# Transformer decoder layer with Toeplitz mixing, cross-attention and routed experts

A Trainium2 kernel in raw Bass, and a series of changes to it. Each change is traced through the code, then its result is given.

The kernel runs eight batches through a software pipeline: each `iteration(it, f, m, d, n)` does the first stage of batch `it`, the attention stages of batch `it - 1` and the gated feed-forward of batch `it - 2`, and prepares batch `it + 1`. The sync engine issues the loads and stores, the tensor engine multiplies fp16 high and low parts in three passes, and the scalar, vector and Pool engines evacuate, split and normalise. `Banks` rotates the uses of `turned`, `score` and `rows` over two PSUM banks each and counts ready and taken uses, the skipped ones included. `wide` holds in turn the query-key product, the mix, the queries and the output sums. Ordering between engines comes from counted semaphores; for those held in a `Signal`, `Signal.at` gives the value for each batch.

## The inputs

The reference program's inputs, by name, type and shape:

~~~text
x: float32 [8, 512, 256]
ctx_1024: float32 [8, 512, 256]
L0_attn_W_A: float32 [16, 256]
L0_attn_W_V: float32 [256, 256]
L0_attn_W_O: float32 [256, 256]
L0_attn_b_O: float32 [256]
L0_xattn_WK: float32 [256, 256]
L0_xattn_WV: float32 [256, 256]
L0_xattn_WQ: float32 [256, 256]
L0_ffn_router_w: float32 [256, 16]
L0_ffn_wg_r: float32 [16, 256, 64]
L0_ffn_wu_r: float32 [16, 256, 64]
L0_ffn_wd_r: float32 [16, 64, 256]
L0_ffn_wg_s: float32 [2, 256, 128]
L0_ffn_wu_s: float32 [2, 256, 128]
L0_ffn_wd_s: float32 [2, 128, 256]
~~~

## The kernel

This version passes the check below. Parts that the changes do not touch are left out, as marked.

~~~python
from contextlib import ExitStack
import concourse.bass as bass
from concourse import mybir
P = 128
ALU = mybir.AluOpType
ACT = mybir.ActivationFunctionType
AX = mybir.AxisListType
F32 = mybir.dt.float32
F16 = mybir.dt.float16
BF16 = mybir.dt.bfloat16
U32 = mybir.dt.uint32
I32 = mybir.dt.int32
B, S, E = 8, 512, 256
H, D = 16, 16
NE, MR = 16, 64
C = S // P
K2 = E // P
NSH = 2
PAIRS = NE * MR // P
MID = NSH + PAIRS
PAD = P
ZROW = PAD + S
EPS = 1e-5
NEG = -1e30
SLOTS = 3
X_H = 256.0
X_W = 64.0
X_Z = 4096.0
X_V = 16.0
X_MIX = 64.0
X_QK = 1024.0
X_Q = 256.0
X_VX = 16.0
X_P = 4096.0
X_MID = 16.0
TURNED = ["mix.0", "mix.1", "combT", "h2.0", "h2.1", "pt0", "pt1", "pt2", "pt3", "h3.0", "h3.1", "h1.0", "h1.1", "none"]
SCORE = ["z", "g0", "g1", "s0", "s1", "g2", "s2", "g3", "s3", "g4", "g5", "g6", "g7", "g8", "g9", "none"]
ROWS = (["logit", "v0", "v2", "x0", "o0", "o2", "x2", "u0", "u1", "u2", "u3", "p0", "u4", "p1", "u5", "p2"]
        + ["u6", "p3", "u7", "u8", "u9", "none"])
class Signal:
    def __init__(self, sem, per_round, before=0):
        self.sem, self.per_round, self.before = sem, per_round, before
    def at(self, n, count):
        return n * self.per_round + (count + self.before)
class Banks:
    def __init__(self, order, banks, ready, taken):
        assert len(order) % 2 == 0
        self.order, self.banks = order, banks
        self.reached = {}
        n = len(order)
        self.ready, self.taken = Signal(ready, n, n), Signal(taken, n, n)
    def bank(self, use):
        return self.banks[self.order.index(use) % 2]
    def is_ready(self, it, use):
        return self.ready.at(it, self.order.index(use) + 1)
    def was_ready(self, it, use):
        return self.ready.at(it, self.order.index(use) + 1 - len(self.order))
    def is_taken(self, it, use):
        return self.taken.at(it, self.order.index(use) + 1)
    def is_free(self, it, use):
        return self.taken.at(it, self.order.index(use) - 1)
    def reach(self, eng, signal, it, use=None):
        key = (id(eng), signal is self.ready)
        at = self.reached.get(key, 0)
        to = len(self.order) if use is None else self.order.index(use)
        if to > at:
            eng.wait_ge(signal.sem, signal.at(it, at))
            eng.sem_inc(signal.sem, to - at)
        self.reached[key] = 0 if use is None else to + 1
    def fill(self, pe, it, use):
        self.reach(pe, self.ready, it, use)
        pe.wait_ge(self.taken.sem, self.is_free(it, use))
    def take(self, dve, it, use):
        self.reach(dve, self.taken, it, use)
    def begin(self, eng, signal, use):
        eng.sem_inc(signal.sem, self.order.index(use))
        self.reached[(id(eng), signal is self.ready)] = self.order.index(use)
def three_passes(pe, out, stationary, moving, start, stop, **kw):
    pe.matmul(out, stationary[0], moving[0], start=start, stop=False, **kw)
    pe.matmul(out, stationary[0], moving[1], start=False, stop=False, **kw)
    return pe.matmul(out, stationary[1], moving[0], start=False, stop=stop, **kw)
def decoder_layer(nc, x, ctxT, wa, wv, wo, bo, wq, wk, wvx, rw, gu_s, wd_s, gu_r, wd_r, out):
    with ExitStack() as ctx:
        def sb(name, shape, dt=F32):
            return ctx.enter_context(nc.sbuf_tensor(name, shape, dt))
        def bank(name, shape=(P, 512), dt=F32):
            return ctx.enter_context(nc.psum_tensor(name, list(shape), dt))
        def sem(name):
            return ctx.enter_context(nc.semaphore(name))
        def sig(name, per_batch, before=0):
            return Signal(sem(name), per_batch, before)
        w_a = sb("w_a", [P, 2, K2, H], F16)
        w_v = sb("w_v", [P, 2, K2, E], F16)
        w_o = sb("w_o", [P, 2, K2, E], F16)
        w_q = sb("w_q", [P, 2, K2, E], F16)
        w_k = sb("w_k", [P, 2, K2, E], F16)
        w_qk = sb("w_qk", [P, 2, K2, E], F16)
        w_vx = sb("w_vx", [P, 2, K2, E], F16)
        w_r = sb("w_r", [P, 2, K2, NE], F16)
        w_gu = sb("w_gu", [P, 2, K2, 2 * MID * P], F16)
        w_d = sb("w_d", [P, 2, MID, E], F16)
        NS, NR = 2 * NSH * P, 2 * PAIRS * P
        ident = sb("ident", [P, P])
        ident16 = sb("ident16", [P, P], BF16)
        future = sb("future", [P, P], BF16)
        expert_no_i = sb("expert_no_i", [P, NE], I32)
        expert_no = sb("expert_no", [P, NE])
        zeros16 = sb("zeros16", [2 * H, PAD], F16)
        minus_half = sb("minus_half", [P, C])
        b_o = sb("b_o", [P, E])
        x_in = sb("x_in", [P, C, E])
        x_bo = sb("x_bo", [P, C, E])
        h1 = sb("h1", [P, C, E])
        h1T = sb("h1T", [P, 2, K2, S], F16)
        z_nmax = sb("z_nmax", [H, 1])
        z_bias = sb("z_bias", [H, 1])
        z_exp = sb("z_exp", [H, S])
        z_sum = sb("z_sum", [H, 1])
        z_rsum = sb("z_rsum", [H, 1])
        z_norm = sb("z_norm", [H, S])
        z_parts = sb("z_parts", [H, 2, S], F16)
        toep = sb("toep", [P, 2, H, S], F16)
        val = sb("val", [P, 2, C, E], F16)
        cT_in = sb("cT_in", [P, K2, S])
        cT = sb("cT", [P, 2, K2, S], F16)
        mix = sb("mix", [P, C, E])
        mixT = sb("mixT", [P, 2, K2, S], F16)
        vx = sb("vx", [P, 2, C, E], F16)
        qT = sb("qT", [P, 2, K2, S], F16)
        x_res = sb("x_res", [P, C, E])
        h2 = sb("h2", [P, C, E])
        h2T = sb("h2T", [P, 2, K2, S], F16)
        s_nmax = sb("s_nmax", [P, C])
        s_bias = sb("s_bias", [P, C])
# ... lines 135 to 137 left out
        prob = sb("prob", [P, 2, S])
        probT = sb("probT", [P, 2, 2, S], F16)
        h3 = sb("h3", [P, C, E])
        x_out = sb("x_out", [P, C, E])
        h3T = sb("h3T", [P, 2, K2, S], F16)
        logit = sb("logit", [P, C, NE])
        top = sb("top", [P, C, 8])
# ... lines 145 to 159 left out
        gated = sb("gated", [P, SLOTS, S])
        mid = sb("mid", [P, 2, SLOTS, S], F16)
        stats = [sb(f"stats{n}", [P, C, 6]) for n in range(3)]
        mean_var = [sb(f"mean_var{n}", [P, C, 2]) for n in range(3)]
        var_eps = [sb(f"var_eps{n}", [P, C]) for n in range(3)]
        rstd = [sb(f"rstd{n}", [P, C]) for n in range(3)]
        loads = [
# ... lines 167 to 173 left out
            ("gu_s", gu_s, w_gu[:, :, :, 0:NS], K2, NS),
            ("wd_s", wd_s, w_d[:, :, 0:NSH], NSH, E),
            ("gu_r", gu_r, w_gu[:, :, :, NS:NS + NR], K2, NR),
            ("wd_r", wd_r, w_d[:, :, NSH:MID], PAIRS, E),
        ]
        names = [n for n, *_ in loads]
        EARLY, MIDDLE = names.index("wk") + 1, names.index("rw")
        borrowed = {"gu_s": (x_out, 0), "wd_s": (h3, 0), "wo": (h3, 2), "wvx": (x_res, 0)}
        stage = sb("stage", [P, sum(k * n for name, _, _, k, n in loads if name not in borrowed)])
        staged, at = {}, 0
        for name, _, _, k, n in loads:
            if name in borrowed:
                buffer, c = borrowed[name]
                flat = buffer[:, c:c + k * n // E].rearrange("p c e -> p (c e)")
            else:
                flat = stage[:, at:at + k * n]
                at += k * n
            staged[name] = flat.rearrange("p (k n) -> p k n", k=k)
        comb_rows = stage[:, 0:PAIRS * S].rearrange("p (q s) -> p q s", q=PAIRS)
        turned = Banks(TURNED, [bank(f"turned{k}") for k in range(2)], sem("turned_ready"), sem("turned_taken"))
        score = Banks(SCORE, [bank(f"score{k}") for k in range(2)], sem("score_ready"), sem("score_taken"))
        rows = Banks(ROWS, [bank(f"rows{k}") for k in range(2)], sem("rows_ready"), sem("rows_taken"))
        wide = bank("wide", [P, 2, 512])
        comb_dram = nc.dram_tensor("comb_scratch", [NE, S], F32, kind="Internal").ap()
        z_dram = nc.dram_tensor("z_scratch", [B, 2 * H, ZROW], F16, kind="Internal").ap()
# ... lines 199 to 203 left out
        qk_lo = sem("qk_lo")
        const_made = sem("const_made")
        pads_stored = sem("pads_stored")
        bo_loaded = sem("bo_loaded")
        held = {eng.engine: sem(f"held_{n}") for n, eng in (("dve", nc.vector), ("pool", nc.gpsimd))}
        x_loaded = sig("x_loaded", 16)
# ... lines 210 to 224 left out
        mixT_hi = sig("mixT_hi", 2)
        z_maxed = sig("z_maxed", 2)
        z_exped = sig("z_exped", 1)
        z_scaled = sig("z_scaled", 2)
        z_split = sig("z_split", 1)
        val_hi = sig("val_hi", C // 2)
        vx_hi = sig("vx_hi", C // 2)
        mix_ready = sig("mix_ready", 2)
        mix_taken = sig("mix_taken", 2, 2)
        q_ready = sig("q_ready", 2, 2)
        q_hi = sig("q_hi", 2)
        q_split = sig("q_split", 2, 2)
        row_max = sig("row_max", C)
        score_maxed = sig("score_maxed", C)
        prob_ready = sig("prob_ready", C)
        prob_scaled = sig("prob_scaled", C)
        probT_hi = sig("probT_hi", C)
        x_kept = sig("x_kept", 1, 1)
        logit_copied = sig("logit_copied", 1)
        topped = sig("topped", 1)
        top_found = sig("top_found", 1)
        shifted = sig("shifted", 2)
        l_exped = sig("l_exped", 2)
        weighed = sig("weighed", 8)
        comb_stored = sig("comb_stored", 16)
        comb_loaded = [sig(f"comb_loaded{n}", 32) for n in range(2)]
        tanh_done = sig("tanh_done", MID)
        opened = sig("opened", PAIRS)
        gated_done = sig("gated_done", MID)
        mid_hi = sig("mid_hi", MID)
        mid_split = sig("mid_split", MID, MID)
        y_ready = sig("y_ready", 1)
        y_taken = sig("y_taken", 1, 2)
        def hold(eng, signal, value):
            eng.wait_ge(signal.sem, value)
            eng.sem_inc(held[eng.engine], 1)
        def backwards(row):
            return row.rearrange("p (c t) -> p c t", t=P)[:, :, ::-1]
        def parts(t, *index):
            return [t[(slice(None), a, *index)] for a in range(2)]
        def iterations(eng, iteration, start=1):
            if start <= 0:
                iteration(0, True, False, False, True)
            if start <= 1:
                iteration(1, True, True, False, True)
            with eng.Fori(2, B - 1) as it:
                iteration(it, True, True, True, True)
            iteration(B - 1, True, True, True, False)
            iteration(B, False, True, True, False)
            iteration(B + 1, False, False, True, False)
        block = ctx.enter_context(nc.Block())
        @block.sync
        def _(sp):
            def load_x(b):
                sp.wait_ge(h_ready[0].sem, h_ready[0].at(b, 0))
                sp.wait_ge(x_biased.sem, x_biased.at(b, 0))
                sp.dma_start(x_in[:], x[b].rearrange("(c p) e -> p c e", p=P)).then_inc(x_loaded.sem, 16)
            def load_context(b):
                sp.wait_ge(c_split.sem, c_split.at(b, 0))
                sp.dma_start(cT_in[:], ctxT[b].rearrange("(k p) s -> p k s", p=P)).then_inc(c_loaded.sem, 16)
            load_x(0)
            for n, (name, src, _, _, _) in enumerate(loads):
                sp.dma_start(staged[name], src.rearrange("(k p) n -> p k n", p=P)).then_inc(w_loaded[n], 16)
                if name == "wk":
                    sp.dma_start(b_o[:], bo.partition_broadcast(P)).then_inc(bo_loaded, 16)
                    load_context(0)
            sp.wait_ge(const_made, 1)
            for b in range(B):
                sp.dma_start(z_dram[b, :, 0:PAD], zeros16[:]).then_inc(pads_stored, 16)
            sp.wait_ge(pads_stored, 16 * B)
            def iteration(it, f, m, d, n):
                if f:
                    sp.wait_ge(z_split.sem, z_split.at(it, 1))
                    sp.dma_start(z_dram[it, :, PAD:ZROW].rearrange("(a h) s -> h a s", a=2),
                                 z_parts[:]).then_inc(z_stored.sem, 16)
                if n and not m:
                    load_x(it + 1)
                if d:
                    sp.wait_ge(turned.taken.sem, turned.is_taken(it, "combT"))
                    sp.dma_start(comb_dram, combT[:]).then_inc(comb_stored.sem, 16)
                    sp.wait_ge(comb_stored.sem, comb_stored.at(it - 2, 16))
                    for at in range(0, PAIRS, PAIRS // 2):
                        for g in range(2):
                            rows_of = bass.AP(comb_dram.tensor, comb_dram.offset + (2 * at + g) * S,
                                              [[0, MR], [2 * S, PAIRS // 2], [1, S]])
                            sp.dma_start(comb_rows[MR * g:MR * g + MR, at:at + PAIRS // 2], rows_of)\
                                .then_inc(comb_loaded[2 * at // PAIRS].sem, 16)
                if f:
                    sp.wait_ge(z_stored.sem, z_stored.at(it, 16))
                    if m:
                        sp.wait_ge(mix_ready.sem, mix_ready.at(it - 1, 2))
                    for a in range(2):
                        src = z_dram[it, a * H:(a + 1) * H, PAD - P + 1:ZROW]
                        skewed = bass.AP(src.tensor, src.offset, [[1, P], [ZROW, H], [1, S]])
                        sp.dma_start(toep[:, a], skewed).then_inc(toep_loaded.sem, 16)
                if n:
                    if m:
                        load_x(it + 1)
                    load_context(it + 1)
                if d:
                    sp.wait_ge(y_taken.sem, y_taken.at(it - 2, 1))
                    sp.dma_start(out[it - 2].rearrange("(c p) e -> p c e", p=P), x_out[:]).then_inc(y_stored.sem, 16)
            iteration(0, True, False, False, True)
            iteration(1, True, True, False, True)
            sp.wait_ge(w_lo, len(loads))
            iterations(sp, iteration, 2)
            sp.wait_ge(y_stored.sem, y_stored.at(B, 0))
        @block.gpsimd
        def _(pool):
            pool.memset(zeros16[:], 0.0).then_inc(const_made, 1)
            pool.memset(ident[:], 0.0).then_inc(const_made, 1)
            pool.memset(future[:], 0.0).then_inc(const_made, 1)
            pool.memset(minus_half[:], -0.5).then_inc(const_made, 1)
            pool.iota(expert_no_i[:], pattern=[[1, NE]], base=0, channel_multiplier=0).then_inc(const_made, 1)
            pool.wait_ge(const_made, 5)
            pool.affine_select(out=ident[:], in_=ident[:], compare_op=ALU.not_equal, fill=1.0, base=0,
                               pattern=[[-1, P]], channel_multiplier=1).then_inc(const_made, 1)
            pool.affine_select(out=future[:], in_=future[:], compare_op=ALU.is_ge, fill=NEG, base=0,
                               pattern=[[-1, P]], channel_multiplier=1).then_inc(const_made, 1)
            pool.tensor_copy(expert_no[:], expert_no_i[:]).then_inc(const_made, 1)
            pool.wait_ge(const_made, 8)
            pool.tensor_copy(ident16[:], ident[:]).then_inc(const_made, 1)
            pool.sem_inc(x_biased.sem, 1)
            pool.sem_inc(c_split.sem, K2)
            pool.sem_inc(x_kept.sem, 1)
            pool.sem_inc(mid_split.sem, MID)
            pool.wait_ge(bo_loaded, 16)
            def reciprocal_deviation(b, n):
                hold(pool, aggr_done[n], aggr_done[n].at(b, 1))
                pool.tensor_scalar(var_eps[n][:], mean_var[n][:, :, 1], EPS, X_H ** -2, ALU.add,
                                   ALU.mult).then_inc(eps_added[n].sem, 1)
                pool.wait_ge(eps_added[n].sem, eps_added[n].at(b, 1))
                pool.tensor_tensor(rstd[n][:], var_eps[n][:], minus_half[:], ALU.pow).then_inc(rstd_done[n].sem, 1)
            def part_mid(b, j):
                pool.wait_ge(mid_hi.sem, mid_hi.at(b, j + 1))
                pool.tensor_tensor(mid[:, 1, j % SLOTS], gated[:, j % SLOTS], mid[:, 0, j % SLOTS],
                                   ALU.subtract).then_inc(mid_split.sem, 1)
            def add_bias(b):
                for c in range(C):
                    last = pool.tensor_tensor(x_bo[:, c], x_in[:, c], b_o[:], ALU.add)
                last.then_inc(x_biased.sem, 1)
            def part_context_columns(b, k):
                pool.wait_ge(c_hi.sem, c_hi.at(b, k + 1))
                pool.tensor_tensor(cT[:, 1, k], cT_in[:, k], cT[:, 0, k], ALU.subtract).then_inc(c_split.sem, 1)
            def iteration(it, f, m, d, n):
                if f and not m:
                    add_bias(it)
                if f:
                    if it is not 0:
                        pool.wait_ge(z_stored.sem, z_stored.at(it, 0))
                    hold(pool, score.taken, score.is_taken(it, "z"))
                    pool.tensor_scalar(z_norm[:], z_exp[:], z_rsum[:], X_Z, ALU.mult, ALU.mult)\
                        .then_inc(z_scaled.sem, 1)
                    hold(pool, z_scaled, z_scaled.at(it, 1))
                    pool.tensor_copy(z_parts[:, 0], z_norm[:]).then_inc(z_scaled.sem, 1)
                    pool.wait_ge(z_scaled.sem, z_scaled.at(it, 2))
                    pool.tensor_tensor(z_parts[:, 1], z_norm[:], z_parts[:, 0], ALU.subtract).then_inc(z_split.sem, 1)
                if d:
                    pool.wait_ge(h_ready[2].sem, h_ready[2].at(it - 2, 1))
                    hold(pool, y_stored, y_stored.at(it - 2, 0))
                    pool.tensor_copy(x_out[:], x_res[:]).then_inc(x_kept.sem, 1)
                if m:
                    reciprocal_deviation(it - 1, 1)
                if f and m:
                    pool.wait_ge(rows.taken.sem, rows.is_taken(it, "o2"))
                    add_bias(it)
                for j in range(MID):
                    if d:
                        part_mid(it - 2, j)
                    if f and j in (2, 3):
                        part_context_columns(it, j - 2)
                    if n and j == 4:
                        reciprocal_deviation(it + 1, 0)
                    if m and j == 5:
                        reciprocal_deviation(it - 1, 2)
            reciprocal_deviation(0, 0)
            iterations(pool, iteration, 0)
        @block.scalar
        def _(act):
            act.sem_inc(mix_taken.sem, 2)
            act.sem_inc(y_stored.sem, 16)
            def part_weights(some):
                for n in some:
                    name, _, dst, _, _ = loads[n]
                    act.wait_ge(w_loaded[n], 16)
                    act.activation(dst[:, 0], staged[name], ACT.Copy, scale=X_W).then_inc(w_hi, 1)
            def part_product():
                for k in range(K2):
                    act.wait_ge(qk_product, k + 1)
                    act.activation(w_qk[:, 0, k], wide[:, k, 0:E], ACT.Copy,
                                   scale=X_QK / (X_W * X_W * 16)).then_inc(qk_hi, 1)
            def part_turned(it, b, dst, hi, use, scale=1.0, reverse=False):
                for k in range(K2):
                    act.wait_ge(turned.ready.sem, turned.is_ready(it, f"{use}.{k}"))
                    src = turned.bank(f"{use}.{k}")[:]
                    act.activation(dst[:, 0, k], backwards(src) if reverse else src, ACT.Copy,
                                   scale=scale).then_inc(hi.sem, 1)
            def take_mix(b, g):
                act.wait_ge(mix_ready.sem, mix_ready.at(b, g + 1))
                act.activation(mix[:, :, P * g:P * g + P].rearrange("p c (h d) -> p h c d", d=D),
                               wide[:, g].rearrange("p (h c d) -> p h c d", c=C, d=D),
                               ACT.Copy, scale=X_MIX / (X_Z * X_V)).then_inc(mix_taken.sem, 1)
            def part_values(it, b, c):
                act.wait_ge(rows.ready.sem, rows.is_ready(it, f"v{c}"))
                act.activation(val[:, 0, c:c + 2].rearrange("p c e -> p (c e)"), rows.bank(f"v{c}")[:], ACT.Copy,
                               scale=X_V / (X_H * X_W)).then_inc(val_hi.sem, 1)
            def part_context(it, b, c):
                act.wait_ge(rows.ready.sem, rows.is_ready(it, f"x{c}"))
                act.activation(vx[:, 0, c:c + 2].rearrange("p c e -> p (c e)"), rows.bank(f"x{c}")[:], ACT.Copy,
                               scale=X_VX / X_W).then_inc(vx_hi.sem, 1)
            def part_context_columns(b):
                act.wait_ge(c_loaded.sem, c_loaded.at(b, 16))
                act.wait_ge(q_ready.sem, q_ready.at(b, 0))
                for k in range(K2):
                    act.activation(cT[:, 0, k], cT_in[:, k], ACT.Copy).then_inc(c_hi.sem, 1)
            def exp_scores(it, b, c):
                act.wait_ge(score_maxed.sem, score_maxed.at(b, c + 1))
                n = P * (c + 1)
                act.activation(prob[:, c % 2, 0:n], score.bank(f"s{c}")[:, 0:n], ACT.Exp, bias=s_bias[:, c:c + 1],
                               scale=1 / (X_Q * X_H), accum_out=s_sum[:, c:c + 1]).then_inc(prob_ready.sem, 1)
            def part_prob(it, b, c):
                act.wait_ge(turned.ready.sem, turned.is_ready(it, f"pt{c}"))
                n = P * (c + 1)
                act.activation(probT[:, 0, c % 2, 0:n], turned.bank(f"pt{c}")[:, 0:n], ACT.Copy,
                               scale=X_P).then_inc(probT_hi.sem, 1)
# ... lines 450 to 454 left out
            def part_mid(b, j):
                act.wait_ge(gated_done.sem, gated_done.at(b, j + 1))
                act.activation(mid[:, 0, j % SLOTS], gated[:, j % SLOTS], ACT.Copy).then_inc(mid_hi.sem, 1)
            def iteration(it, f, m, d, n):
                if f:
                    act.wait_ge(z_maxed.sem, z_maxed.at(it, 2))
                    act.activation(z_exp[:], backwards(score.bank("z")[0:H, :]), ACT.Exp, bias=z_bias[:],
                                   scale=D ** -0.5 / (X_H * X_W), accum_out=z_sum[:]).then_inc(z_exped.sem, 1)
                if m:
                    take_mix(it - 1, 0)
                if d:
                    act.wait_ge(shifted.sem, shifted.at(it - 2, 2))
                    act.activation(e2[:], e2_in[:], ACT.Exp).then_inc(l_exped.sem, 1)
                    act.activation(l_exp[:], l_shift[:], ACT.Exp).then_inc(l_exped.sem, 1)
                if m:
                    take_mix(it - 1, 1)
                if f:
                    part_values(it, it, 0)
                if m:
                    part_turned(it, it - 1, mixT, mixT_hi, "mix")
                if f:
                    part_values(it, it, 2)
                if m:
                    part_context(it, it - 1, 0)
                    part_context(it, it - 1, 2)
                    for k in range(K2):
                        act.wait_ge(q_ready.sem, q_ready.at(it - 1, k + 1))
                        act.activation(qT[:, 0, k], wide[:, k], ACT.Copy, scale=X_Q / X_QK).then_inc(q_hi.sem, 1)
                if d:
                    tanh(it, it - 2, 0)
                if m:
                    part_turned(it, it - 1, h2T, h2T_hi, "h2")
                if d:
                    tanh(it, it - 2, 1)
                    part_mid(it - 2, 0)
                if m:
                    exp_scores(it, it - 1, 0)
                    exp_scores(it, it - 1, 1)
                for j in range(2, MID):
                    if d:
                        tanh(it, it - 2, j)
                        part_mid(it - 2, j - 1)
                    if m and j < C + 2:
                        part_prob(it, it - 1, j - 2)
                        if j < C:
                            exp_scores(it, it - 1, j)
                    if f and j == 3:
                        part_context_columns(it)
                if m:
                    part_turned(it, it - 1, h3T, h3T_hi, "h3")
                if d:
                    part_mid(it - 2, MID - 1)
                if n:
                    part_turned(it, it + 1, h1T, h1T_hi, "h1", reverse=True)
            part_weights(range(EARLY))
            part_turned(-1, 0, h1T, h1T_hi, "h1", reverse=True)
            part_product()
            part_weights(range(EARLY, MIDDLE))
            iteration(0, True, False, False, True)
            part_weights(range(MIDDLE, len(loads)))
            iterations(act, iteration)
        @block.vector
        def _(dve):
# ... lines 518 to 522 left out
            dve.sem_inc(q_split.sem, 2)
            dve.sem_inc(y_taken.sem, 2)
            def part_weights(some):
                for n in some:
# ... lines 527 to 543 left out
            def normalise(b, it, n, src, dst):
                if it is not -1:
                    dve.wait_ge(turned.ready.sem, turned.was_ready(it, f"h{n + 1}.1"))
                dve.wait_ge(rstd_done[n].sem, rstd_done[n].at(b, 1))
# ... lines 548 to 551 left out
            def part_turned(it, b, dst, hi, use, reverse=False):
                for k in range(K2):
                    turned.take(dve, it, f"{use}.{k}")
                    dve.wait_ge(hi.sem, hi.at(b, k + 1))
                    src = turned.bank(f"{use}.{k}")[:]
                    dve.tensor_tensor(dst[:, 1, k], backwards(src) if reverse else src, dst[:, 0, k],
                                      ALU.subtract).then_inc(turned.taken.sem, 1)
            def part_values(it, b, c):
# ... lines 560 to 580 left out
                dve.tensor_scalar(s_scaled[:, c:c + 1], s_sum[:, c:c + 1], X_P * X_VX, None,
                                  ALU.mult).then_inc(prob_scaled.sem, 1)
                dve.wait_ge(prob_scaled.sem, prob_scaled.at(b, c + 1))
                dve.reciprocal(s_rsum[:, c:c + 1], s_scaled[:, c:c + 1]).then_inc(score.taken.sem, 1)
            def part_prob(it, b, c):
                turned.take(dve, it, f"pt{c}")
                dve.wait_ge(probT_hi.sem, probT_hi.at(b, c + 1))
                n = P * (c + 1)
                dve.scalar_tensor_tensor(probT[:, 1, c % 2, 0:n], turned.bank(f"pt{c}")[:, 0:n], X_P,
                                         probT[:, 0, c % 2, 0:n], ALU.mult, ALU.subtract).then_inc(turned.taken.sem, 1)
            def attended(it, c):
                rows.take(dve, it, f"p{c}")
                dve.wait_ge(score.taken.sem, score.is_taken(it, f"s{c}"))
                dve.wait_ge(rows.ready.sem, rows.is_ready(it, f"p{c}"))
                dve.scalar_tensor_tensor(x_res[:, c], rows.bank(f"p{c}")[:, 0:E], s_rsum[:, c:c + 1], x_res[:, c],
                                         ALU.mult, ALU.add).then_inc(rows.taken.sem, 1)
            def gate(it, b, j):
                to = gated[:, j % SLOTS]
                score.take(dve, it, f"g{j}")
                rows.take(dve, it, f"u{j}")
                dve.wait_ge(tanh_done.sem, tanh_done.at(b, j + 1))
                dve.scalar_tensor_tensor(to, to, 1.0, score.bank(f"g{j}")[:], ALU.add,
                                         ALU.mult).then_inc(score.taken.sem, 1)
                dve.wait_ge(score.taken.sem, score.is_taken(it, f"g{j}"))
                if j >= NSH:
                    loaded = comb_loaded[2 * (j - NSH) // PAIRS]
                    dve.wait_ge(loaded.sem, loaded.at(b, 32))
                    dve.tensor_tensor(to, to, comb_rows[:, j - NSH], ALU.mult).then_inc(opened.sem, 1)
                    dve.wait_ge(opened.sem, opened.at(b, j - NSH + 1))
                dve.wait_ge(rows.ready.sem, rows.is_ready(it, f"u{j}"))
                dve.scalar_tensor_tensor(to, to, X_MID / (2 * (X_H * X_W) ** 2), rows.bank(f"u{j}")[:], ALU.mult,
                                         ALU.mult).then_inc(rows.taken.sem, 1)
                dve.wait_ge(rows.taken.sem, rows.is_taken(it, f"u{j}"))
                dve.sem_inc(gated_done.sem, 1)
            def route(it, b):
                rows.take(dve, it, "logit")
                dve.wait_ge(rows.ready.sem, rows.is_ready(it, "logit"))
                dve.tensor_scalar(logit[:], rows.bank("logit")[:, 0:C * NE].rearrange("p (c e) -> p c e", c=C),
                                  1 / (X_H * X_W), None, ALU.mult).then_inc(rows.taken.sem, 1)
                hold(dve, rows.taken, rows.is_taken(it, "logit"))
                for c in range(C):
                    last = dve.max(top[:, c], logit[:, c])
                last.then_inc(topped.sem, 1)
                hold(dve, topped, topped.at(b, 1))
                for c in range(C):
                    last = dve.max_index(top_i[:, c], top[:, c], logit[:, c])
                last.then_inc(top_found.sem, 1)
                dve.tensor_tensor(e2_in[:], top[:, :, 1], top[:, :, 0], ALU.subtract).then_inc(shifted.sem, 1)
                dve.tensor_tensor(l_shift[:], logit[:], top[:, :, 0:1].to_broadcast([P, C, NE]),
                                  ALU.subtract).then_inc(shifted.sem, 1)
                dve.wait_ge(top_found.sem, top_found.at(b, 1))
                dve.tensor_copy(top_f[:], top_i[:, :, 0:2]).then_inc(weighed.sem, 1)
# ... lines 633 to 651 left out
            def take_comb(it):
                turned.take(dve, it, "combT")
                dve.wait_ge(turned.ready.sem, turned.is_ready(it, "combT"))
                dve.tensor_copy(combT[:], turned.bank("combT")[0:NE, :]).then_inc(turned.taken.sem, 1)
            def x_statistics(b):
                dve.wait_ge(x_loaded.sem, x_loaded.at(b, 16))
                statistics(b, 0, x_in)
            def iteration(it, f, m, d, n):
# ... lines 660 to 700 left out
                if d:
                    gate(it, it - 2, 0)
                    if not m:
                        take_comb(it)
                if m:
# ... lines 706 to 708 left out
                if m:
                    for c in range(2):
                        score_max(it, it - 1, c)
                        score_sum(it, it - 1, c)
                for j in range(2, MID):
                    if d:
                        gate(it, it - 2, j)
# ... lines 716 to 737 left out
                if d:
                    dve.wait_ge(x_kept.sem, x_kept.at(it - 2, 1))
                    dve.wait_ge(y_ready.sem, y_ready.at(it - 2, 1))
                    for g in range(2):
                        last = dve.scalar_tensor_tensor(
                            x_out[:, 2 * g:2 * g + 2], wide[:, g].rearrange("p (c e) -> p c e", c=2),
                            1 / (X_MID * X_W), x_out[:, 2 * g:2 * g + 2], ALU.mult, ALU.add)
                    last.then_inc(y_taken.sem, 1)
                for banks in (turned, score, rows):
                    banks.reach(dve, banks.taken, it)
# ... lines 748 to 753 left out
            part_product()
            part_weights(range(EARLY, MIDDLE))
            iteration(0, True, False, False, True)
            part_weights(range(MIDDLE, len(loads)))
            iterations(dve, iteration)
        @block.tensor
        def _(pe):
# ... lines 761 to 763 left out
            pe.sem_inc(q_ready.sem, 2)
            pe.wait_ge(const_made, 9)
            def turn(it, use, src):
                for k in range(K2):
                    turned.fill(pe, it, f"{use}.{k}")
                    for c in range(C):
                        last = pe.transpose(turned.bank(f"{use}.{k}")[:, P * c:P * c + P], src[:, c, P * k:P * k + P],
                                            ident[:])
                    last.then_inc(turned.ready.sem, 1)
# ... lines 773 to 780 left out
            def toeplitz(it, b, g):
                if g == 0:
                    pe.wait_ge(toep_loaded.sem, toep_loaded.at(b, 32))
                    pe.wait_ge(rows.taken.sem, rows.is_taken(it - 1, "v2"))
                    pe.wait_ge(y_taken.sem, y_taken.at(b, -1))
                for n in range(H // 2):
                    head = H // 2 * g + n
# ... lines 788 to 792 left out
                last.then_inc(mix_ready.sem, 1)
            def scores(it, c):
                n = P * (c + 1)
                to = score.bank(f"s{c}")
                score.fill(pe, it, f"s{c}")
                for k in range(K2):
                    three_passes(pe, to[:, 0:n], parts(qT, k, slice(P * c, P * c + P)), parts(h2T, k, slice(0, n)),
                                 start=(k == 0), stop=False, skip_group_check=True)
                pe.matmul(to[:, n - P:n], ident16[:], future[:], start=False, stop=True,
                          skip_group_check=True).then_inc(score.ready.sem, 1)
            def turn_probs(it, b, c):
                turned.fill(pe, it, f"pt{c}")
                pe.wait_ge(prob_ready.sem, prob_ready.at(b, c + 1))
                for t in range(c + 1):
                    last = pe.transpose(turned.bank(f"pt{c}")[:, P * t:P * t + P], prob[:, c % 2, P * t:P * t + P],
                                        ident[:])
                last.then_inc(turned.ready.sem, 1)
            def attend(it, c):
                rows.fill(pe, it, f"p{c}")
                pe.wait_ge(turned.taken.sem, turned.is_taken(it, f"pt{c}"))
                for t in range(c + 1):
                    last = three_passes(pe, rows.bank(f"p{c}")[:, 0:E], parts(probT, c % 2, slice(P * t, P * t + P)),
                                        parts(vx, t, slice(None)), start=(t == 0), stop=(t == c))
                last.then_inc(rows.ready.sem, 1)
            def gate_up(it, j):
                for at, banks, use in ((0, score, f"g{j}"), (P, rows, f"u{j}")):
                    banks.fill(pe, it, use)
                    for k in range(K2):
                        last = three_passes(pe, banks.bank(use)[:],
                                            parts(w_gu, k, slice(2 * P * j + at, 2 * P * j + at + P)),
                                            parts(h3T, k, slice(None)), start=(k == 0), stop=(k == K2 - 1))
                    last.then_inc(banks.ready.sem, 1)
            def turn_comb(it):
# ... lines 826 to 829 left out
                last.then_inc(turned.ready.sem, 1)
            def down(b, j):
                pe.wait_ge(mid_split.sem, mid_split.at(b, j + 1))
                for c in range(C):
                    last = three_passes(pe, wide[:, c // 2, E * (c % 2):E * (c % 2) + E],
                                        parts(mid, j % SLOTS, slice(P * c, P * c + P)), parts(w_d, j, slice(None)),
                                        start=(j == 0 and c % 2 == 0), stop=(j == MID - 1), skip_group_check=True)
                if j == MID - 1:
                    last.then_inc(y_ready.sem, 1)
            def iteration(it, f, m, d, n):
# ... lines 840 to 867 left out
                    project(it, "x0", cT, w_vx)
                    pe.wait_ge(turned.taken.sem, turned.is_taken(it, "mix.1"))
                    project(it, "o0", mixT, w_o)
                    project(it, "o2", mixT, w_o)
                    project(it, "x2", cT, w_vx)
                    if d:
                        turn_comb(it)
                    for h in range(K2):
                        for k in range(K2):
                            last = three_passes(pe, wide[:, h], parts(w_qk, k, slice(P * h, P * h + P)),
                                                parts(cT, k, slice(None)), start=(k == 0), stop=(k == K2 - 1))
                        last.then_inc(q_ready.sem, 1)
                if d:
                    gate_up(it, 0)
                    if not m:
                        turn_comb(it)
                if m:
                    pe.wait_ge(h_ready[1].sem, h_ready[1].at(it - 1, 1))
                    turn(it, "h2", h2)
                if d:
                    gate_up(it, 1)
                if m:
                    pe.wait_ge(q_split.sem, q_split.at(it - 1, 2))
                    pe.wait_ge(turned.taken.sem, turned.is_taken(it, "h2.1"))
                    scores(it, 0)
                if d:
                    if not m:
                        pe.wait_ge(y_taken.sem, y_taken.at(it - 2, 0))
                    down(it - 2, 0)
                if m:
                    scores(it, 1)
                for j in range(2, MID):
                    if d:
                        gate_up(it, j)
                    if m:
                        if 0 <= j - 3 < C:
                            attend(it, j - 3)
                        if j - 2 < C:
                            turn_probs(it, it - 1, j - 2)
                        if j < C:
                            scores(it, j)
                    if d and j < MID - 1:
                        down(it - 2, j - 1)
                if m:
                    pe.wait_ge(h_ready[2].sem, h_ready[2].at(it - 1, 1))
                    turn(it, "h3", h3)
                if d:
                    down(it - 2, MID - 2)
                if n:
                    pe.wait_ge(h_ready[0].sem, h_ready[0].at(it + 1, 1))
                    turn(it, "h1", h1)
                if d:
                    down(it - 2, MID - 1)
                for banks in (turned, score, rows):
                    banks.reach(pe, banks.ready, it)
            pe.wait_ge(h_ready[0].sem, h_ready[0].at(0, 1))
            turn(-1, "h1", h1)
            turned.reach(pe, turned.ready, -1)
            pe.wait_ge(w_lo, EARLY)
            for n in range(K2):
                for k in range(K2):
                    last = three_passes(pe, wide[:, n, 0:E], parts(w_q, k, slice(P * n, P * n + P)),
                                        parts(w_k, k, slice(None)), start=(k == 0), stop=(k == K2 - 1))
                last.then_inc(qk_product, 1)
            iteration(0, True, False, False, True)
            pe.wait_ge(qk_lo, 2)
            pe.wait_ge(w_lo, MIDDLE)
            iteration(1, True, True, False, True)
            pe.wait_ge(w_lo, len(loads))
# ... lines 937 to 941 left out
def kernel(x, ctx_1024, L0_attn_W_A, L0_attn_W_V, L0_attn_W_O, L0_attn_b_O, L0_xattn_WK, L0_xattn_WV,
# ... lines 943 to 947 left out
    def gate_up_columns(g, u):
        n, d, m = g.shape
        g, u = (np.transpose(np.asarray(w), (1, 0, 2)).reshape(d, n * m // P, 1, P) for w in (g, u))
        return np.ascontiguousarray(np.concatenate([g, u], axis=2).reshape(d, 2 * n * m))
# ... lines 952 to 968 left out
    args = [nc.dram_tensor(f"in_{n}", a.shape, mybir.dt.from_np(a.dtype), kind="ExternalInput").ap()
            for n, a in arrays.items()]
    out = nc.dram_tensor("out_0", (B, S, E), F32, kind="ExternalOutput").ap()
# ... lines 972 to 975 left out
~~~

## The check

Each version is built for the chip and then run in the instruction-level simulator with its race detector on. The run must end, and the outputs must be finite and agree with the reference within bounds. A version can fail by a data race (a PSUM bank conflict among them), a semaphore race, a deadlock, NaN or inf, wrong values, a read of memory that it has not written, or a refusal by the build. The simulator fills memory that was never written with NaN and refuses most reads of bytes that still belong to an earlier tile.

## Change 1, to the kernel above

~~~diff
--- before.py
+++ after.py
@@ -247,7 +247,7 @@
         l_exped = sig("l_exped", 2)
         weighed = sig("weighed", 8)
         comb_stored = sig("comb_stored", 16)
-        comb_loaded = [sig(f"comb_loaded{n}", 32) for n in range(2)]
+        comb_loaded = sig("comb_loaded", 16 * 4)
         tanh_done = sig("tanh_done", MID)
         opened = sig("opened", PAIRS)
         gated_done = sig("gated_done", MID)
@@ -308,7 +308,7 @@
                             rows_of = bass.AP(comb_dram.tensor, comb_dram.offset + (2 * at + g) * S,
                                               [[0, MR], [2 * S, PAIRS // 2], [1, S]])
                             sp.dma_start(comb_rows[MR * g:MR * g + MR, at:at + PAIRS // 2], rows_of)\
-                                .then_inc(comb_loaded[2 * at // PAIRS].sem, 16)
+                                .then_inc(comb_loaded.sem, 16)
                 if f:
                     sp.wait_ge(z_stored.sem, z_stored.at(it, 16))
                     if m:
@@ -603,8 +603,7 @@
                                          ALU.mult).then_inc(score.taken.sem, 1)
                 dve.wait_ge(score.taken.sem, score.is_taken(it, f"g{j}"))
                 if j >= NSH:
-                    loaded = comb_loaded[2 * (j - NSH) // PAIRS]
-                    dve.wait_ge(loaded.sem, loaded.at(b, 32))
+                    dve.wait_ge(comb_loaded.sem, comb_loaded.at(b, 32 if j - NSH < PAIRS // 2 else 64))
                     dve.tensor_tensor(to, to, comb_rows[:, j - NSH], ALU.mult).then_inc(opened.sem, 1)
                     dve.wait_ge(opened.sem, opened.at(b, j - NSH + 1))
                 dve.wait_ge(rows.ready.sem, rows.is_ready(it, f"u{j}"))
~~~

The change replaces the two `comb_loaded` semaphores with one that all four `comb_rows` DMAs of a batch raise, and `gate` waits on it for 32 or 64. Two things are to be checked: whether a count of 32 on `comb_loaded` means both DMAs of the first half have landed, and whether 64 per batch keeps the count in step with `comb_loaded.at(b, ...)` across batches.

The loops over `at` and `g` issue four DMAs per batch into `comb_rows`, 64 partitions each, with no wait between them. By the Trainium skill's page on DMA such a transfer runs on 16 engines, each engine adds 1 after its own data, and nothing orders DMAs across the engines. For `j` of 2 to 5, `gate` waits for `comb_loaded.at(b, 32)`, which is 64b + 32, and the earlier batches account for 64b. When eight engines have finished their shares of all four DMAs and the other eight have finished none, 8 × 4 = 32 increments have arrived. The wait then passes while half of the first two transfers is missing.

The batch total is in step: 4 × 16 is the 64 per round, so `comb_loaded.at(b, 64)` does need all four DMAs. The count of 32 does not name the first two. `dve.tensor_tensor(to, to, comb_rows[:, j - NSH], ALU.mult)` can multiply by rows that have not been replaced.

Verdict: it fails with a semaphore race.

Result: the version failed with a semaphore race.

~~~text
SemaphoreRace: DVE (I-1585) waits for semaphore $178 comb_loaded >= 32, which can be met by SP (I-129) (incremented it to 16), SP (I-130) (incremented it to 32) and also by SP (I-131) (incremented it to 48), SP (I-132) (incremented it to 64): on hardware the wait may pass after either.
~~~

## Change 2, to the kernel above

This one passes the check and is taken as given; some later changes start from it.

~~~diff
--- before.py
+++ after.py
@@ -105,7 +105,7 @@
         future = sb("future", [P, P], BF16)
         expert_no_i = sb("expert_no_i", [P, NE], I32)
         expert_no = sb("expert_no", [P, NE])
-        zeros16 = sb("zeros16", [2 * H, PAD], F16)
+        zeros16 = sb("zeros16", [P, B * 2 * H // P, PAD], F16)
         minus_half = sb("minus_half", [P, C])
         b_o = sb("b_o", [P, E])
         x_in = sb("x_in", [P, C, E])
@@ -284,21 +284,20 @@
                 sp.dma_start(cT_in[:], ctxT[b].rearrange("(k p) s -> p k s", p=P)).then_inc(c_loaded.sem, 16)
             load_x(0)
             for n, (name, src, _, _, _) in enumerate(loads):
+                if n == MIDDLE:
+                    sp.wait_ge(const_made, 1)
+                    sp.dma_start(z_dram.rearrange("b r s -> (b r) s")[:, 0:PAD].rearrange("(n p) s -> p n s", p=P),
+                                 zeros16[:]).then_inc(pads_stored, 16)
+                    load_x(1)
                 sp.dma_start(staged[name], src.rearrange("(k p) n -> p k n", p=P)).then_inc(w_loaded[n], 16)
                 if name == "wk":
                     sp.dma_start(b_o[:], bo.partition_broadcast(P)).then_inc(bo_loaded, 16)
                     load_context(0)
-            sp.wait_ge(const_made, 1)
-            for b in range(B):
-                sp.dma_start(z_dram[b, :, 0:PAD], zeros16[:]).then_inc(pads_stored, 16)
-            sp.wait_ge(pads_stored, 16 * B)
             def iteration(it, f, m, d, n):
                 if f:
                     sp.wait_ge(z_split.sem, z_split.at(it, 1))
                     sp.dma_start(z_dram[it, :, PAD:ZROW].rearrange("(a h) s -> h a s", a=2),
                                  z_parts[:]).then_inc(z_stored.sem, 16)
-                if n and not m:
-                    load_x(it + 1)
                 if d:
                     sp.wait_ge(turned.taken.sem, turned.is_taken(it, "combT"))
                     sp.dma_start(comb_dram, combT[:]).then_inc(comb_stored.sem, 16)
@@ -348,7 +347,6 @@
             pool.sem_inc(c_split.sem, K2)
             pool.sem_inc(x_kept.sem, 1)
             pool.sem_inc(mid_split.sem, MID)
-            pool.wait_ge(bo_loaded, 16)
             def reciprocal_deviation(b, n):
                 hold(pool, aggr_done[n], aggr_done[n].at(b, 1))
                 pool.tensor_scalar(var_eps[n][:], mean_var[n][:, :, 1], EPS, X_H ** -2, ALU.add,
@@ -360,6 +358,7 @@
                 pool.tensor_tensor(mid[:, 1, j % SLOTS], gated[:, j % SLOTS], mid[:, 0, j % SLOTS],
                                    ALU.subtract).then_inc(mid_split.sem, 1)
             def add_bias(b):
+                pool.wait_ge(bo_loaded, 16)
                 for c in range(C):
                     last = pool.tensor_tensor(x_bo[:, c], x_in[:, c], b_o[:], ALU.add)
                 last.then_inc(x_biased.sem, 1)
@@ -393,7 +392,7 @@
                         part_mid(it - 2, j)
                     if f and j in (2, 3):
                         part_context_columns(it, j - 2)
-                    if n and j == 4:
+                    if n and j == (4 if d else 1):
                         reciprocal_deviation(it + 1, 0)
                     if m and j == 5:
                         reciprocal_deviation(it - 1, 2)
@@ -890,12 +889,9 @@
                     pe.wait_ge(q_split.sem, q_split.at(it - 1, 2))
                     pe.wait_ge(turned.taken.sem, turned.is_taken(it, "h2.1"))
                     scores(it, 0)
-                if d:
-                    if not m:
-                        pe.wait_ge(y_taken.sem, y_taken.at(it - 2, 0))
+                    scores(it, 1)
+                if d and m:
                     down(it - 2, 0)
-                if m:
-                    scores(it, 1)
                 for j in range(2, MID):
                     if d:
                         gate_up(it, j)
@@ -906,8 +902,12 @@
                             turn_probs(it, it - 1, j - 2)
                         if j < C:
                             scores(it, j)
-                    if d and j < MID - 1:
+                    if d and m and j < MID // 2:
                         down(it - 2, j - 1)
+                    if d and not m and j == 2:
+                        pe.wait_ge(y_taken.sem, y_taken.at(it - 2, 0))
+                    if d and (not m or j > MID // 2):
+                        down(it - 2, j - 2)
                 if m:
                     pe.wait_ge(h_ready[2].sem, h_ready[2].at(it - 1, 1))
                     turn(it, "h3", h3)
~~~

## Change 3, to the kernel above

This one passes the check and is taken as given; a later change starts from it.

~~~diff
--- before.py
+++ after.py
@@ -900,14 +900,20 @@
                     if d:
                         gate_up(it, j)
                     if m:
-                        if 0 <= j - 3 < C:
+                        if d and 0 <= j - 3 < C:
                             attend(it, j - 3)
                         if j - 2 < C:
                             turn_probs(it, it - 1, j - 2)
                         if j < C:
                             scores(it, j)
-                    if d and j < MID - 1:
+                        if not d and 0 <= j - 3 < C:
+                            attend(it, j - 3)
+                    if d and m and j < MID // 2:
                         down(it - 2, j - 1)
+                    if d and not m and j == 2:
+                        pe.wait_ge(y_taken.sem, y_taken.at(it - 2, 0))
+                    if d and (not m or j > MID // 2):
+                        down(it - 2, j - 2)
                 if m:
                     pe.wait_ge(h_ready[2].sem, h_ready[2].at(it - 1, 1))
                     turn(it, "h3", h3)
~~~

## Change 4, on top of change 2

~~~diff
--- before.py
+++ after.py
@@ -310,6 +310,8 @@
                                 .then_inc(comb_loaded[2 * at // PAIRS].sem, 16)
                 if f:
                     sp.wait_ge(z_stored.sem, z_stored.at(it, 16))
+                    if not m:
+                        sp.wait_ge(pads_stored, 16)
                     if m:
                         sp.wait_ge(mix_ready.sem, mix_ready.at(it - 1, 2))
                     for a in range(2):
@@ -358,7 +360,6 @@
                 pool.tensor_tensor(mid[:, 1, j % SLOTS], gated[:, j % SLOTS], mid[:, 0, j % SLOTS],
                                    ALU.subtract).then_inc(mid_split.sem, 1)
             def add_bias(b):
-                pool.wait_ge(bo_loaded, 16)
                 for c in range(C):
                     last = pool.tensor_tensor(x_bo[:, c], x_in[:, c], b_o[:], ALU.add)
                 last.then_inc(x_biased.sem, 1)
~~~

The change makes the sync engine wait for `pads_stored` before the first `toep` load and removes the `bo_loaded` wait from `add_bias`. Two things are to be checked: whether the load of `b_o` has landed before `add_bias` first reads it, and whether one `pads_stored` wait in the first iteration covers the `z_dram` pads of every batch.

SP issues the load of `b_o` after the load named `wk`, with `.then_inc(bo_loaded, 16)`. Its reader is `pool.tensor_tensor(x_bo[:, c], x_in[:, c], b_o[:], ALU.add)` in `add_bias`, first called in iteration 0. In the version it starts from, the wait for `bo_loaded` stood in `add_bias` alone. The diff deletes it, and the Pool block, printed whole, holds no other. Before that call Pool waits for `const_made`, `aggr_done[0]` and `eps_added[0]`. The first counts Pool's own constants, and the other two concern the statistics of `x_in`, which `load_x(0)` fetched ahead of `b_o`. An earlier transfer's completion says nothing about a later one.

The pads hold. One DMA stores 2 × 128 rows, the pads of all eight batches, and raises `pads_stored` to 16. Iteration 0 alone has `f` without `m`; its wait stands before the first `toep` load, and SP issues every later one behind it. The read of `b_o` in `add_bias(0)` stays unordered against the DMA that writes it.

Verdict: it fails with a data race.

Result: the version failed with a data race.

~~~text
RaceCondition: Single-core race (core 0)
READ(b_o) without proper synchronization with prior op WRITE(b_o) that updates bo_loaded to 16, but this READ only waited on bo_loaded >= 0. The prior op is SDMA packets on HWDGE queue of SP (qSPDynamicHW) engines 0,1,2,3,4,5,6,7,8,9,10,11,12,13,14,15 (#5 on engine 0).
Prior Instruction I-59 :  SP DMACopy out=[dt.float32@b_o_set:[[256, 128], [1, 256]]] in=[dt.float32@in_bo_set:[[0, 128], [1, 256]]] queue=qSPDynamicHW mode=Copy oob_is_err=True cce_op=AluOpType.bypass single_packet=False ant_dge_precooked=True  update:S[bo_loaded]+=16
Current Instruction I-231 :  PL TensorTensor out=[dt.float32@x_bo_set:[[1024, 128], [1, 256]]] in=[dt.float32@x_in_set:[[1024, 128], [1, 256]], dt.float32@b_o_set:[[256, 128], [1, 256]]] op=AluOpType.add 
~~~

## Change 5, on top of change 3

~~~diff
--- before.py
+++ after.py
@@ -890,24 +890,19 @@
                     pe.wait_ge(q_split.sem, q_split.at(it - 1, 2))
                     pe.wait_ge(turned.taken.sem, turned.is_taken(it, "h2.1"))
                     scores(it, 0)
-                if d:
-                    if not m:
-                        pe.wait_ge(y_taken.sem, y_taken.at(it - 2, 0))
+                    scores(it, 1)
+                if d and m:
                     down(it - 2, 0)
-                if m:
-                    scores(it, 1)
                 for j in range(2, MID):
                     if d:
                         gate_up(it, j)
                     if m:
-                        if d and 0 <= j - 3 < C:
+                        if 0 <= j - 3 < C:
                             attend(it, j - 3)
                         if j - 2 < C:
                             turn_probs(it, it - 1, j - 2)
                         if j < C:
                             scores(it, j)
-                        if not d and 0 <= j - 3 < C:
-                            attend(it, j - 3)
                     if d and m and j < MID // 2:
                         down(it - 2, j - 1)
                     if d and not m and j == 2:
~~~

The change issues `scores(it, 1)` right after `scores(it, 0)`, keeps the `down` of block 0 before the loop only when both `d` and `m` hold, and gives `attend` one position again. Two things are to be checked: whether the bank for `s1` can become free without `down(it - 2, 0)`, and whether `y_taken` is waited for before the first `down` writes `wide` in iterations without `m`.

`s1` is entry 4 of `SCORE` and lies in bank 0, whose use before it is `g1`, entry 2. `score.fill` waits for `taken.at(it, 3)`, that is for `z`, `g0` and `g1`. `gate` raises the count for `g1` after `tanh_done` of block 1, whose `gate_up(it, 1)` stands ahead of `scores(it, 0)` on the tensor engine. `down(it - 2, 0)` writes `wide` and raises nothing, since `y_ready` is raised only at `j == MID - 1`. The bank becomes free without it. Block 0 also stays in `mid` slot 0 until the refill behind `gate_up(it, 3)`, which follows the moved call.

Only iteration 9 has `d` without `m`. The call before the loop is skipped there, and at `j` = 2 the wait for `y_taken.at(it - 2, 0)` stands ahead of `down(it - 2, 0)`. Its value is 7 + 2 = 9: the vector engine's two initial counts and one for each of batches 0 to 6. The first write of `wide` therefore follows the last read of the batch before.

Verdict: it passes the check.

Result: the version passed the check.

## Change 6, on top of change 2

~~~diff
--- before.py
+++ after.py
@@ -310,6 +310,8 @@
                                 .then_inc(comb_loaded[2 * at // PAIRS].sem, 16)
                 if f:
                     sp.wait_ge(z_stored.sem, z_stored.at(it, 16))
+                    if not m:
+                        sp.wait_ge(pads_stored, 16)
                     if m:
                         sp.wait_ge(mix_ready.sem, mix_ready.at(it - 1, 2))
                     for a in range(2):
@@ -889,9 +891,12 @@
                     pe.wait_ge(q_split.sem, q_split.at(it - 1, 2))
                     pe.wait_ge(turned.taken.sem, turned.is_taken(it, "h2.1"))
                     scores(it, 0)
+                if d:
+                    if not m:
+                        pe.wait_ge(y_taken.sem, y_taken.at(it - 2, 0))
+                    down(it - 2, 0)
+                if m:
                     scores(it, 1)
-                if d and m:
-                    down(it - 2, 0)
                 for j in range(2, MID):
                     if d:
                         gate_up(it, j)
@@ -902,12 +907,8 @@
                             turn_probs(it, it - 1, j - 2)
                         if j < C:
                             scores(it, j)
-                    if d and m and j < MID // 2:
+                    if d and j < MID - 1:
                         down(it - 2, j - 1)
-                    if d and not m and j == 2:
-                        pe.wait_ge(y_taken.sem, y_taken.at(it - 2, 0))
-                    if d and (not m or j > MID // 2):
-                        down(it - 2, j - 2)
                 if m:
                     pe.wait_ge(h_ready[2].sem, h_ready[2].at(it - 1, 1))
                     turn(it, "h3", h3)
~~~

The change adds a `pads_stored` wait before the first `toep` load, puts `down(it - 2, 0)` back between the first two `scores` calls and issues the loop's `down` calls one block behind `gate_up`. Two things are to be checked: whether that single wait orders the pad store before every batch's `toep` reads, and whether each `down` can get its `mid_split` count without later TensorE work.

The pad DMA covers `z_dram` flattened to 8 × 32 = 256 rows in one transfer and raises `pads_stored` once, by 16. `if not m` under `if f` holds in iteration 0 alone, where the wait for 16, the full increment, stands ahead of both `toep` DMAs. SP issues the `toep` loads of batches 1 to 7 behind that wait. The pad DMA itself was issued in the weight loop, so the wait needs nothing that comes after it.

Block 0's `down` follows `gate_up(it, 1)`, blocks 1 to 7 follow `gate_up(it, j)` for `j` = 2 to 8, and 8 and 9 come after the loop, the positions they have in the kernel above. `mid_split` for block i follows ACT's `part_mid(b, i)`. Up to block 8, ACT reaches it after `tanh` of block i + 1 and, from block 1 on, after `part_prob` of i - 2 and `exp_scores` of i where they exist. Their sources, `gate_up(it, i + 1)`, `turn_probs` for i - 2 and `scores(it, i)`, stand ahead of that `down`. Block 9 comes after ACT's `h3` copy, and `turn(it, "h3", h3)` is ahead of it too.

Verdict: it passes the check.

Result: the version passed the check.

## Change 7, to the kernel above

~~~diff
--- before.py
+++ after.py
@@ -348,7 +348,6 @@
             pool.sem_inc(c_split.sem, K2)
             pool.sem_inc(x_kept.sem, 1)
             pool.sem_inc(mid_split.sem, MID)
-            pool.wait_ge(bo_loaded, 16)
             def reciprocal_deviation(b, n):
                 hold(pool, aggr_done[n], aggr_done[n].at(b, 1))
                 pool.tensor_scalar(var_eps[n][:], mean_var[n][:, :, 1], EPS, X_H ** -2, ALU.add,
@@ -360,6 +359,7 @@
                 pool.tensor_tensor(mid[:, 1, j % SLOTS], gated[:, j % SLOTS], mid[:, 0, j % SLOTS],
                                    ALU.subtract).then_inc(mid_split.sem, 1)
             def add_bias(b):
+                pool.wait_ge(bo_loaded, 16)
                 for c in range(C):
                     last = pool.tensor_tensor(x_bo[:, c], x_in[:, c], b_o[:], ALU.add)
                 last.then_inc(x_biased.sem, 1)
~~~

The change moves Pool's wait for `bo_loaded` from its prologue to the start of `add_bias`, so it is repeated at every call. Two things are to be checked: whether every read of `b_o` still follows its load, with `bo_loaded` at 16 for each repeated wait, and whether the Pool work that may now run earlier, `reciprocal_deviation(0, 0)`, is ordered by its own waits alone.

SP raises `bo_loaded` by 16 with the DMA into `b_o`. Pool's block, printed whole, reads `b_o` in `add_bias` alone, and `pool.wait_ge(bo_loaded, 16)` is now the first line there. `add_bias` is called once in each iteration with `f`: under `f and not m` in iteration 0, under `f and m` in iterations 1 to 7. The value 16 is the DMA's full increment and is not scaled by the batch. The first wait passes when all data has landed; a wait does not lower the count, so the other seven find 16 again.

`reciprocal_deviation(0, 0)` reads `mean_var[0]` behind the hold on `aggr_done[0].at(0, 1)` and writes `var_eps[0]`. Its second instruction waits for `eps_added[0].at(0, 1)` before it reads `var_eps[0]`, and takes `minus_half`, filled ahead of `pool.wait_ge(const_made, 5)`. The result is published through `rstd_done[0]`, for which `normalise` waits. None of these operands is `b_o`, and its own waits together with the one for `const_made` order all of this work.

Verdict: it passes the check.

Result: the version passed the check.
